# Four-step blocking of the recurrence's residual write, a repacked side-work timetable, and a batch-major regrouping of the cumulative stage

A Trainium2 kernel in Tile, reviewed for correctness before it was run.

## The reference

~~~python
import numpy as np
import jax
import jax.numpy as jnp
def _softmax(x, axis=-1):
    return jax.nn.softmax(x, axis=axis)
def _gelu(x):
    return jax.nn.gelu(x, approximate=True)
def _silu(x):
    return jax.nn.silu(x)
def _sigmoid(x):
    return jax.nn.sigmoid(x)
def _layernorm(x, axis=-1, eps=1e-05):
    m = jnp.mean(x, axis=axis, keepdims=True)
    v = jnp.var(x, axis=axis, keepdims=True)
    return (x - m) / jnp.sqrt(v + eps)
def _scatter_add(tgt, idx, src, axis=0):
    return tgt.at[idx].add(src)
def _segment_sum(src, seg, n):
    return jax.ops.segment_sum(src, seg, n)
kernel_name = 'mk_cond_resid_d4_seqx_r4_c06ce8'
def setup_inputs(seed: int=0):
    np.random.seed(seed)
    _w = jnp.asarray
    def _rec_inputs():
        import jax
        import jax.numpy as jnp
        _rk = jax.random.key(seed)
        x = 4.136e-05 + 0.9999 * jax.random.normal(jax.random.fold_in(_rk, 1), (32, 256, 256), jnp.float32)
        _lenS = 256 - jax.random.randint(jax.random.fold_in(_rk, 7), (32,), 0, max(1, 256 // 4) + 1, jnp.int32)
        _lenS2 = 256 - jax.random.randint(jax.random.fold_in(_rk, 8), (32,), 0, max(1, 256 // 4) + 1, jnp.int32)
        cond_1024 = -0.00608245 + 1.00131 * jax.random.normal(jax.random.fold_in(_rk, 11), (32, 256), jnp.float32)
        return (x, cond_1024)
    x, cond_1024 = _rec_inputs()
    def _L0_cond_setup():
        import jax, jax.numpy as jnp
        import numpy as np
        B, T, D_IN, V_IN, E = (64, 128, 256, 256, 256)
        key = jax.random.key(seed)
        ks = jax.random.split(key, 16)
        s = 0.01
        return {'video': jax.random.normal(ks[0], (B, V_IN), jnp.float32), 'seq': jax.random.normal(ks[1], (B, T, D_IN), jnp.float32), 'W_z': jax.random.normal(ks[2], (D_IN, E), jnp.float32) * s, 'U_z': jax.random.normal(ks[3], (E, E), jnp.float32) * s, 'C_z': jax.random.normal(ks[4], (V_IN, E), jnp.float32) * s, 'b_z': jnp.zeros((E,), jnp.float32), 'W_r': jax.random.normal(ks[5], (D_IN, E), jnp.float32) * s, 'U_r': jax.random.normal(ks[6], (E, E), jnp.float32) * s, 'C_r': jax.random.normal(ks[7], (V_IN, E), jnp.float32) * s, 'b_r': jnp.zeros((E,), jnp.float32), 'W': jax.random.normal(ks[8], (D_IN, E), jnp.float32) * s, 'U': jax.random.normal(ks[9], (E, E), jnp.float32) * s, 'C': jax.random.normal(ks[10], (V_IN, E), jnp.float32) * s, 'b': jnp.zeros((E,), jnp.float32)}
    _L0_cond_all = _L0_cond_setup()
    _L0_cond_in = {k: v for k, v in _L0_cond_all.items() if k in ('W_z', 'U_z', 'C_z', 'b_z', 'W_r', 'U_r', 'C_r', 'b_r', 'W', 'U', 'C', 'b')}
    del _L0_cond_all
    def _L1_cond_setup():
        import jax, jax.numpy as jnp
        import numpy as np
        LATENT = 256
        key = jax.random.key(seed)
        k1, k2, k3, k4 = jax.random.split(key, 4)
        B, T, D = (64, 128, LATENT)
        h_t = jax.random.normal(k1, (B, D), dtype=jnp.float32)
        z = jax.random.normal(k2, (B, T, D), dtype=jnp.float32)
        bound = 1.0 / np.sqrt(2 * D)
        W = jax.random.uniform(k3, (D, 2 * D), minval=-bound, maxval=bound, dtype=jnp.float32)
        b = jax.random.uniform(k4, (D,), minval=-bound, maxval=bound, dtype=jnp.float32)
        alpha = jnp.full((D,), 0.1, dtype=jnp.float32)
        return {'h_t': h_t, 'z': z, 'W': W, 'b': b, 'alpha': alpha}
    _L1_cond_all = _L1_cond_setup()
    _L1_cond_in = {k: v for k, v in _L1_cond_all.items() if k in ('W', 'b', 'alpha')}
    del _L1_cond_all
    def _L2_cond_setup():
        import jax, jax.numpy as jnp
        import numpy as np
        EPS = 1e-08
        key = jax.random.key(seed)
        ks = jax.random.split(key, 8)
        B, S, D, H = (8, 512, 256, 256)
        scale = 1.0 / np.sqrt(D)
        return {'input_seq': jax.random.normal(ks[0], (B, S, D), dtype=jnp.float32), 'initial_hidden': jax.random.normal(ks[1], (B, H), dtype=jnp.float32), 'W_f': jax.random.normal(ks[2], (H, D), dtype=jnp.float32) * scale, 'b_f': jnp.zeros((H,), dtype=jnp.float32), 'W_i': jax.random.normal(ks[3], (H, D), dtype=jnp.float32) * scale, 'b_i': jnp.zeros((H,), dtype=jnp.float32), 'W_h': jax.random.normal(ks[4], (H, D), dtype=jnp.float32) * scale, 'b_h': jnp.zeros((H,), dtype=jnp.float32)}
    _L2_cond_all = _L2_cond_setup()
    _L2_cond_in = {k: v for k, v in _L2_cond_all.items() if k in ('W_f', 'b_f', 'W_i', 'b_i', 'W_h', 'b_h')}
    del _L2_cond_all
    def _L3_cond_setup():
        import jax, jax.numpy as jnp
        import numpy as np
        RANK = 8
        LN_EPS = 1e-05
        key = jax.random.key(seed)
        ks = jax.random.split(key, 8)
        B, T, D = (16, 256, 256)
        A = 256
        I = 256
        OUT = D * RANK * 4
        s = 0.02
        return {'x': jax.random.normal(ks[0], (B, T, D), jnp.float32), 'ada_emb': jax.random.normal(ks[1], (B, A), jnp.float32), 'base_up': jax.random.normal(ks[2], (D, D), jnp.float32) * s, 'base_down': jax.random.normal(ks[3], (D, D), jnp.float32) * s, 'ln_gamma': jnp.ones((A,), jnp.float32), 'ln_beta': jnp.zeros((A,), jnp.float32), 'W1': jax.random.normal(ks[4], (A, I), jnp.float32) / np.sqrt(A), 'bias1': jnp.zeros((I,), jnp.float32), 'W2': jax.random.normal(ks[5], (I, OUT), jnp.float32) / np.sqrt(I), 'bias2': jnp.zeros((OUT,), jnp.float32)}
    _L3_cond_all = _L3_cond_setup()
    _L3_cond_in = {k: v for k, v in _L3_cond_all.items() if k in ('base_up', 'base_down', 'ln_gamma', 'ln_beta', 'W1', 'bias1', 'W2', 'bias2')}
    del _L3_cond_all
    return {'x': x, 'cond_1024': cond_1024, 'L0_cond_W_z': _L0_cond_in['W_z'], 'L0_cond_U_z': _L0_cond_in['U_z'], 'L0_cond_C_z': _L0_cond_in['C_z'], 'L0_cond_b_z': _L0_cond_in['b_z'], 'L0_cond_W_r': _L0_cond_in['W_r'], 'L0_cond_U_r': _L0_cond_in['U_r'], 'L0_cond_C_r': _L0_cond_in['C_r'], 'L0_cond_b_r': _L0_cond_in['b_r'], 'L0_cond_W': _L0_cond_in['W'], 'L0_cond_U': _L0_cond_in['U'], 'L0_cond_C': _L0_cond_in['C'], 'L0_cond_b': _L0_cond_in['b'], 'L1_cond_W': _L1_cond_in['W'], 'L1_cond_b': _L1_cond_in['b'], 'L1_cond_alpha': _L1_cond_in['alpha'], 'L2_cond_W_f': _L2_cond_in['W_f'], 'L2_cond_b_f': _L2_cond_in['b_f'], 'L2_cond_W_i': _L2_cond_in['W_i'], 'L2_cond_b_i': _L2_cond_in['b_i'], 'L2_cond_W_h': _L2_cond_in['W_h'], 'L2_cond_b_h': _L2_cond_in['b_h'], 'L3_cond_base_up': _L3_cond_in['base_up'], 'L3_cond_base_down': _L3_cond_in['base_down'], 'L3_cond_ln_gamma': _L3_cond_in['ln_gamma'], 'L3_cond_ln_beta': _L3_cond_in['ln_beta'], 'L3_cond_W1': _L3_cond_in['W1'], 'L3_cond_bias1': _L3_cond_in['bias1'], 'L3_cond_W2': _L3_cond_in['W2'], 'L3_cond_bias2': _L3_cond_in['bias2']}
def reference(x, cond_1024, L0_cond_W_z, L0_cond_U_z, L0_cond_C_z, L0_cond_b_z, L0_cond_W_r, L0_cond_U_r, L0_cond_C_r, L0_cond_b_r, L0_cond_W, L0_cond_U, L0_cond_C, L0_cond_b, L1_cond_W, L1_cond_b, L1_cond_alpha, L2_cond_W_f, L2_cond_b_f, L2_cond_W_i, L2_cond_b_i, L2_cond_W_h, L2_cond_b_h, L3_cond_base_up, L3_cond_base_down, L3_cond_ln_gamma, L3_cond_ln_beta, L3_cond_W1, L3_cond_bias1, L3_cond_W2, L3_cond_bias2):
    import jax
    import jax.numpy as jnp
    def _L0_cond_ref(video, seq, W_z, U_z, C_z, b_z, W_r, U_r, C_r, b_r, W, U, C, b):
        import jax, jax.numpy as jnp
        import numpy as np
        B, T, D_IN, V_IN, E = (64, 128, 256, 256, 256)
        vz = video @ C_z + b_z
        vr = video @ C_r + b_r
        vh = video @ C + b
        xz = jnp.einsum('btd,de->bte', seq, W_z)
        xr = jnp.einsum('btd,de->bte', seq, W_r)
        xh = jnp.einsum('btd,de->bte', seq, W)
        def step(h, xs):
            xzt, xrt, xht = xs
            z = jax.nn.sigmoid(xzt + h @ U_z + vz)
            r = jax.nn.sigmoid(xrt + h @ U_r + vr)
            hh = jnp.tanh(xht + r * h @ U + vh)
            h_new = (1.0 - z) * h + z * hh
            return (h_new, h_new)
        h0 = jnp.zeros((seq.shape[0], U.shape[0]), seq.dtype)
        xs = (jnp.swapaxes(xz, 0, 1), jnp.swapaxes(xr, 0, 1), jnp.swapaxes(xh, 0, 1))
        _, out_t = jax.lax.scan(step, h0, xs)
        return jnp.swapaxes(out_t, 0, 1)
    def _L1_cond_ref(h_t, z, W, b, alpha):
        import jax, jax.numpy as jnp
        import numpy as np
        LATENT = 256
        D = h_t.shape[-1]
        Wh = W[:, :D]
        Wz = W[:, D:]
        leak = 1.0 - alpha
        def step(h, z_t):
            gate = jax.nn.sigmoid(h @ Wh.T + z_t @ Wz.T + b)
            h_new = jnp.tanh(h * leak + gate * z_t)
            return (h_new, h_new)
        _, hs = jax.lax.scan(step, h_t, jnp.swapaxes(z, 0, 1))
        return jnp.swapaxes(hs, 0, 1)
    def _L2_cond_ref(input_seq, initial_hidden, W_f, b_f, W_i, b_i, W_h, b_h):
        import jax, jax.numpy as jnp
        import numpy as np
        EPS = 1e-08
        forget_gate = jax.nn.sigmoid(jnp.einsum('bsd,hd->bsh', input_seq, W_f) + b_f)
        input_gate = jax.nn.sigmoid(jnp.einsum('bsd,hd->bsh', input_seq, W_i) + b_i)
        gate_sum = forget_gate + input_gate + EPS
        forget_norm = forget_gate / gate_sum
        input_norm = input_gate / gate_sum
        candidate = jnp.einsum('bsd,hd->bsh', input_seq, W_h) + b_h
        new_info = input_norm * candidate
        log_ret = jnp.log(forget_norm + EPS)
        log_cumprod = jnp.cumsum(log_ret, axis=1)
        B, _, H = log_cumprod.shape
        padded = jnp.concatenate([jnp.zeros((B, 1, H), dtype=log_cumprod.dtype), log_cumprod], axis=1)
        scaling = jnp.exp(log_cumprod[:, -1:, :] - padded[:, :-1, :])
        hidden = jnp.cumsum(scaling * new_info, axis=1)
        hidden = hidden + jnp.exp(log_cumprod) * initial_hidden[:, None, :]
        return hidden
    def _L3_cond_ref(x, ada_emb, base_up, base_down, ln_gamma, ln_beta, W1, bias1, W2, bias2):
        import jax, jax.numpy as jnp
        import numpy as np
        RANK = 8
        LN_EPS = 1e-05
        B, T, D = x.shape
        R = RANK
        mu = jnp.mean(ada_emb, axis=-1, keepdims=True)
        var = jnp.mean(jnp.square(ada_emb - mu), axis=-1, keepdims=True)
        c = (ada_emb - mu) / jnp.sqrt(var + LN_EPS) * ln_gamma + ln_beta
        h = jax.nn.gelu(c @ W1 + bias1, approximate=False)
        w = h @ W2 + bias2
        a1, b1, a2, b2 = [t.reshape(B, D, R) for t in jnp.split(w, 4, axis=-1)]
        u = jnp.einsum('btd,bdr->btr', x, a2)
        mid = jnp.einsum('btd,dl->btl', x, base_down) + jnp.einsum('btr,blr->btl', u, b2)
        mid = jax.nn.gelu(mid, approximate=False)
        v = jnp.einsum('blr,btl->btr', b1, mid)
        out = jnp.einsum('btl,kl->btk', mid, base_up) + jnp.einsum('bkr,btr->btk', a1, v)
        return x + out
    x = x + _L0_cond_ref(cond_1024, x, L0_cond_W_z, L0_cond_U_z, L0_cond_C_z, L0_cond_b_z, L0_cond_W_r, L0_cond_U_r, L0_cond_C_r, L0_cond_b_r, L0_cond_W, L0_cond_U, L0_cond_C, L0_cond_b)
    x = x + _L1_cond_ref(cond_1024, x, L1_cond_W, L1_cond_b, L1_cond_alpha)
    x = x + _L2_cond_ref(x, cond_1024, L2_cond_W_f, L2_cond_b_f, L2_cond_W_i, L2_cond_b_i, L2_cond_W_h, L2_cond_b_h)
    x = x + _L3_cond_ref(x, cond_1024, L3_cond_base_up, L3_cond_base_down, L3_cond_ln_gamma, L3_cond_ln_beta, L3_cond_W1, L3_cond_bias1, L3_cond_W2, L3_cond_bias2)
    return x
_drawn_inputs = setup_inputs
def setup_inputs(seed=0):
    import zlib
    import numpy as np
    out = dict(_drawn_inputs(seed))
    spreads = {'L0_cond_b_z': (0.0, 2.0),
     'L0_cond_b_r': (0.0, 2.0),
     'L0_cond_b': (0.0, 0.1),
     'L1_cond_alpha': (0.10000000149011612, 0.6),
     'L2_cond_b_f': (0.0, 2.0),
     'L2_cond_b_i': (0.0, 2.0),
     'L2_cond_b_h': (0.0, 2.0),
     'L3_cond_ln_gamma': (1.0, 0.2),
     'L3_cond_ln_beta': (0.0, 0.1),
     'L3_cond_bias1': (0.0, 0.1),
     'L3_cond_bias2': (0.0, 0.1)}
    factors = {'L0_cond_W_z': 6.018,
     'L0_cond_U_z': 44.35,
     'L0_cond_C_z': 8.0,
     'L0_cond_W_r': 64.0,
     'L0_cond_U_r': 64.0,
     'L0_cond_C_r': 56.228,
     'L1_cond_b': 8.0,
     'L2_cond_W_f': 4.16,
     'L2_cond_W_i': 4.186,
     'L3_cond_base_up': 3.98,
     'L3_cond_base_down': 3.858,
     'L2_cond_W_h': 2.77}
    for name, (base, spread) in spreads.items():
        noise = np.random.default_rng([zlib.crc32(name.encode()), seed]).standard_normal(out[name].shape)
        drawn = base * np.exp(spread * noise) if base else spread * noise
        out[name] = jnp.asarray(drawn.astype(out[name].dtype))
    for name, factor in factors.items():
        out[name] = (out[name] * factor).astype(out[name].dtype)
    return out
~~~

## The kernel before

This version passed the check below.

~~~python
from contextlib import ExitStack
import concourse.bass as bass
import concourse.tile as tile
from concourse import mybir
from concourse.masks import make_identity
from concourse._compat import with_exitstack
FP = mybir.dt.float32
BF = mybir.dt.bfloat16
AF = mybir.ActivationFunctionType
ALU = mybir.AluOpType
AX = mybir.AxisListType
PSUM = bass.MemoryType.PSUM
P = 128
B = 32
T = 256
D = 256
NC = D // P
TB = 8
Q = 4
SQ = P // Q
S = D // Q
NB = T // TB
R = 8
GB = 4
NG = B // GB
EPS = 1e-8
VECS = ["l1_alpha", "b_f", "b_i", "b_c", "gamma", "beta", "bias1"]
@with_exitstack
def kernel_body(ctx: ExitStack, tc: tile.TileContext, a, out: bass.AP):
    nc = tc.nc
    const = ctx.enter_context(tc.tile_pool(name="const", bufs=1))
    big = ctx.enter_context(tc.tile_pool(name="big", bufs=1))
    def load_w(pool, name):
        w = pool.tile([P, NC, D], FP, name=f"w_{name}", tag=f"w_{name}")
        nc.sync.dma_start(out=w, in_=a[name].rearrange("(k p) e -> p k e", p=P))
        return w
    ident = const.tile([P, P], FP, name="ident")
    make_identity(nc, ident)
    ones = const.tile([P, T], FP, name="ones")
    nc.gpsimd.memset(ones, 1.0)
    eps_ln = const.tile([P, 1], FP, name="eps_ln")
    nc.gpsimd.memset(eps_ln, 1e-5)
    eps_log = const.tile([P, 1], FP, name="eps_log")
    nc.gpsimd.memset(eps_log, EPS)
    eps_sq = const.tile([P, 1], FP, name="eps_sq")
    nc.gpsimd.memset(eps_sq, EPS * EPS)
    condT = const.tile([P, NC, B], FP, name="condT")
    nc.sync.dma_start(out=condT, in_=a["condT"].rearrange("(k p) b -> p k b", p=P))
    vecs = const.tile([P, len(VECS), NC], FP, name="vecs")
    nc.sync.dma_start(out=vecs, in_=a["vecs"])
    def flat(x):
        return x.rearrange("p c b -> p (c b)")
    def vec(name, c):
        i = VECS.index(name)
        return vecs[:, i, c : c + 1]
    X2 = big.tile([P, NC, B, T], FP, name="X2")
    hyT = const.tile([P, NC, B], FP, name="hyT")
    dram = ctx.enter_context(tc.tile_pool(name="dram", bufs=1, space=bass.MemoryType.DRAM))
    w_ada = dram.tile([B, R * 4 * D], FP, name="w_ada")
    cum_w = []
    adapted = [dram.tile([GB, P, 2, NC * D], FP, name=f"adapted_{g}") for g in range(NG)]
    with ExitStack() as rec:
        rw = rec.enter_context(tc.tile_pool(name="rec_w", bufs=1))
        xp = rec.enter_context(tc.tile_pool(name="rec_x", bufs=3))
        sp = rec.enter_context(tc.tile_pool(name="rec_s", bufs=6))
        def load_wq(name, g):
            w = rw.tile([P, NC, Q, g * S], FP, name=f"w_{name}", tag=f"w_{name}")
            nc.sync.dma_start(out=w, in_=a[name].rearrange("(k p) j n -> p k j n", p=P))
            return w
        w_c = load_wq("C_rzh", 3)
        bias_rows = rw.tile([P, Q, 4 * S], FP, name="bias_rows")
        nc.sync.dma_start(
            out=bias_rows.rearrange("p j n -> p (j n)"), in_=a["bias_rows"].partition_broadcast(P)
        )
        w_x = load_wq("W_rzh", 3)
        xTs = {}
        def load_x(i):
            xTs[i] = xp.tile([P, NC, TB, B], FP, name=f"xT_{i}", tag="xT")
            nc.sync.dma_start(out=xTs[i], in_=a["xT"][:, i])
        load_x(0)
        w_urz = load_wq("U_rz", 2)
        w_uh = load_wq("U_h", 1)
        w_1z = load_wq("l1_Wz", 1)
        w_1h = load_wq("l1_Wh", 1)
        load_x(1)
        cond = rw.tile([B, D], FP, name="cond")
        nc.sync.dma_start(out=cond, in_=a["cond"])
        w_1 = load_w(rw, "W1")
        nw_urz = rw.tile([P, NC, Q, 2 * S], FP, name="nw_urz")
        nc.vector.tensor_scalar(nw_urz, w_urz, -1.0, None, ALU.mult)
        leak = rw.tile([P, NC, B], FP, name="leak")
        for e in range(NC):
            nc.vector.tensor_scalar(
                leak[:, e], ones[:, :B], vec("l1_alpha", e), None, ALU.subtract
            )
        eye4f = rw.tile([P, B], FP, name="eye4f")
        for s in range(1, Q):
            nc.vector.tensor_add(
                eye4f,
                ident[:, 0:B] if s == 1 else eye4f,
                ident[:, s * B : (s + 1) * B],
            )
        eye4 = rw.tile([P, B], BF, name="eye4")
        nc.vector.tensor_copy(eye4, eye4f)
        parts = rw.tile([P, Q, 4 * S], BF, name="parts")
        with ExitStack() as setup:
            vw = setup.enter_context(tc.tile_pool(name="set_v", bufs=1))
            pp = setup.enter_context(tc.tile_pool(name="set_ps", bufs=2, space=PSUM))
            v = vw.tile([P, Q, 4 * S], FP, name="v")
            for half in range(2):
                pv = pp.tile([P, 2, 3 * S], FP, name="pv", tag="pv")
                for s in range(Q):
                    for k in range(NC):
                        nc.tensor.matmul(
                            pv[s * B : (s + 1) * B].rearrange("p j n -> p (j n)"),
                            condT[:, k, :],
                            w_c[:, k, 2 * half : 2 * half + 2, :].rearrange("p j n -> p (j n)"),
                            start=(k == 0),
                            stop=(k == NC - 1),
                        )
                hs = slice(2 * half, 2 * half + 2)
                nc.vector.tensor_add(v[:, hs, 0 : 3 * S], pv, bias_rows[:, hs, 0 : 3 * S])
            nc.vector.tensor_copy(v[:, :, 3 * S :], bias_rows[:, :, 3 * S :])
            nc.vector.memset(parts, 0.0)
            part = vw.tile([P, Q, 4 * S], BF, name="part")
            for s in range(3):
                ss = slice(s * B, (s + 1) * B)
                nc.vector.tensor_copy(part, v)
                nc.vector.tensor_copy(parts[ss], part[ss])
                if s < 2:
                    nc.vector.tensor_sub(v, v, part)
            mu = rw.tile([B, 1], FP, name="mu")
            nc.vector.tensor_reduce(mu, cond, AX.X, ALU.add)
            nc.vector.tensor_scalar(mu, mu, 1.0 / D, None, ALU.mult)
            xc = rw.tile([B, D], FP, name="xc")
            nc.vector.tensor_scalar(xc, cond, mu, None, ALU.subtract)
            sq = rw.tile([B, D], FP, name="sq")
            nc.vector.tensor_mul(sq, xc, xc)
            var = rw.tile([B, 1], FP, name="var")
            nc.vector.tensor_reduce(var, sq, AX.X, ALU.add)
            sd = rw.tile([B, 1], FP, name="sd")
            nc.scalar.activation(sd, var, AF.Sqrt, bias=eps_ln[:B], scale=1.0 / D)
            rs = rw.tile([B, 1], FP, name="rs")
            nc.vector.reciprocal(rs, sd)
            cn = rw.tile([B, D], FP, name="cn")
            nc.vector.tensor_scalar(cn, xc, rs, None, ALU.mult)
            cT = rw.tile([P, NC, B], FP, name="cT")
            for k in range(NC):
                pt = pp.tile([P, B], FP, name="pt", tag="pt")
                nc.tensor.transpose(pt, cn[:, k * P : (k + 1) * P], ident[:B, :B])
                nc.vector.tensor_scalar(
                    cT[:, k, :], pt, vec("gamma", k), vec("beta", k), ALU.mult, ALU.add
                )
            for e in range(NC):
                ph = pp.tile([P, B], FP, name="ph", tag="pt")
                for k in range(NC):
                    nc.tensor.matmul(
                        ph,
                        w_1[:, k, e * P : (e + 1) * P],
                        cT[:, k, :],
                        start=(k == 0),
                        stop=(k == NC - 1),
                    )
                nc.scalar.activation(hyT[:, e, :], ph, AF.Gelu, bias=vec("bias1", e))
        pa = rec.enter_context(tc.tile_pool(name="rec_pa", bufs=2, space=PSUM))
        ax = rec.enter_context(tc.tile_pool(name="aux", bufs=2))
        px = rec.enter_context(tc.tile_pool(name="aux_ps", bufs=4, space=PSUM))
        down = load_w(rw, "base_down")
        up = load_w(rw, "base_upT")
        transfers, products, moves, additions = {}, {}, {}, {}
        def at(when, t, f, *args):
            when.setdefault(t, []).append((f, args))
        CH = 512
        NW = R * 4 * D // (Q * CH)
        def ada_weights(n, t):
            c0 = n * Q * CH
            tiles = {}
            def load():
                w2 = tiles["w2"] = ax.tile([P, NC, Q, CH], FP, name="w2", tag="w2")
                nc.sync.dma_start(
                    out=w2,
                    in_=a["W2"][:, :, c0 : c0 + Q * CH].rearrange("p k (j n) -> p k j n", j=Q),
                )
                b2 = tiles["b2"] = ax.tile([P, CH], FP, name="b2", tag="b2")
                for j in range(Q):
                    nc.sync.dma_start(
                        out=b2[j * B : (j + 1) * B],
                        in_=a["bias2"][c0 + j * CH : c0 + (j + 1) * CH].partition_broadcast(B),
                    )
            def multiply(k):
                if k == 0:
                    tiles["pw"] = px.tile([P, CH], FP, name="pw", tag="px")
                for j in range(Q):
                    nc.tensor.matmul(
                        tiles["pw"][j * B : (j + 1) * B],
                        hyT[:, k, :],
                        tiles["w2"][:, k, j, :],
                        start=(k == 0),
                        stop=(k == NC - 1),
                        skip_group_check=True,
                        tile_position=(0, j * B),
                    )
            def move(half):
                if half == 0:
                    tiles["wn"] = ax.tile([P, CH], FP, name="wn", tag="wn")
                hs = bass.ts(half, CH // 2)
                nc.scalar.copy(tiles["wn"][:, hs], tiles["pw"][:, hs])
            def add(half):
                wn, hs = tiles["wn"], bass.ts(half, CH // 2)
                nc.gpsimd.tensor_add(wn[:, hs], wn[:, hs], tiles["b2"][:, hs])
            def store():
                for j in range(Q):
                    nc.sync.dma_start(
                        out=w_ada[:, c0 + j * CH : c0 + (j + 1) * CH],
                        in_=tiles["wn"][j * B : (j + 1) * B],
                    )
            at(transfers, t - 12, load)
            for k in range(NC):
                at(products, t + k, multiply, k)
            for half in range(2):
                at(moves, t + 2 + half, move, half)
                at(additions, t + 3 + half, add, half)
            at(transfers, t + 5, store)
        A1, B1, A2, B2 = range(4)
        wbs = {}
        def ada_rows(g):
            wb = wbs[g] = ax.tile([P, 4, D], FP, name="wb", tag="wb")
            for j in range(GB):
                nc.sync.dma_start(
                    out=wb[j * SQ : j * SQ + R],
                    in_=w_ada[g * GB + j].rearrange("(r s d) -> r s d", s=4, d=D),
                )
        def ada_matrix(g, m, t):
            left, right, base = ((A2, B2, down), (B1, A1, up))[m]
            pws, ws = [], []
            def multiply(c):
                for j in range(GB):
                    if c == 0:
                        pws.append(px.tile([P, NC, D], FP, name="pw", tag="px"))
                    rows = slice(j * SQ, j * SQ + R)
                    nc.tensor.matmul(
                        pws[j][:, c, :],
                        wbs[g][rows, left, c * P : (c + 1) * P],
                        wbs[g][rows, right, :],
                        start=True,
                        stop=True,
                        tile_position=(j * SQ, 0),
                    )
            def move(c, j):
                if c == 0:
                    ws.append(ax.tile([P, NC, D], FP, name="wm", tag="wm", bufs=6))
                nc.scalar.copy(ws[j][:, c], pws[j][:, c])
            def add(c, j):
                nc.gpsimd.tensor_add(ws[j][:, c], ws[j][:, c], base[:, c])
            def store(j):
                nc.sync.dma_start(
                    out=adapted[g][j, :, m], in_=ws[j].rearrange("p c d -> p (c d)")
                )
            for c in range(NC):
                at(products, t + c, multiply, c)
                for j in range(GB):
                    at(moves, t + 1 + c * GB + j, move, c, j)
                    at(additions, t + 2 + c * GB + j, add, c, j)
            for j in range(GB):
                at(transfers, t + 3 + GB + j, store, j)
        def cum_weights():
            cum_w.extend(load_w(big, name) for name in ("W_f", "W_i", "W_c"))
        at(transfers, 1, cum_weights)
        for n in range(NW):
            ada_weights(n, 20 + 8 * n)
        for g in range(NG):
            at(transfers, 56 + 22 * g, ada_rows, g)
            for m in range(2):
                ada_matrix(g, m, 62 + 22 * g + 11 * m)
        assert max(*transfers, *products, *moves, *additions) < T
        def due(when, t):
            for f, args in when.get(t, ()):
                f(*args)
        def product(ps, cols, hT, w):
            for k in range(NC):
                for j in range(Q):
                    last = nc.tensor.matmul(
                        ps[j * B : (j + 1) * B, cols],
                        hT[:, k, :],
                        w[:, k, j, :],
                        start=False,
                        stop=False,
                        skip_group_check=True,
                        tile_position=(0, j * B),
                    )
            return last
        def after(later, earlier):
            tc.add_manual_dep(
                later.ins,
                earlier.ins.name,
                mybir.DependencyInfo(mybir.DependencyClass.Sync, mybir.DependencyReason.DATA),
                reason="a wait taken early",
            )
        def begin(tag, cols, steps):
            n = cols.stop - cols.start
            ps = pa.tile([P, 512], FP, name=f"p_{tag}", tag=f"p_{tag}")
            for j in range(Q):
                nc.tensor.matmul(
                    ps[j * B : (j + 1) * B, 0 : steps * n].rearrange("p (u n) -> p u n", n=n),
                    eye4,
                    parts[:, j, cols].unsqueeze(1).to_broadcast([P, steps, n]),
                    start=True,
                    stop=False,
                    skip_group_check=True,
                    tile_position=(0, j * B),
                )
            return ps
        U0, U1 = 2, 8
        def cols_0(t, first, last):
            at = t // 2 % U0 * 3 * S
            return slice(at + first * S, at + (last + 1) * S)
        def cols_1(s):
            return slice(s % U1 * S, (s % U1 + 1) * S)
        def step_tile(name, bufs=None):
            return sp.tile([P, NC, B], FP, name=name, tag=name, bufs=bufs)
        def turned(name, src):
            dst = step_tile(name)
            nc.vector.transpose(flat(dst), src)
            return dst
        def x_of(t):
            return xTs[t // TB][:, :, t % TB, :]
        p_0, p_1, x1s = {}, {}, {}
        def project(t):
            if t // 2 % U0 == 0:
                ps = begin("0", slice(0, 3 * S), U0)
                for u in range(U0):
                    p_0[t + 2 * u] = ps
            return product(p_0[t], cols_0(t, 0, 2), x_of(t), w_x)
        with tc.manual_schedule():
            hT = step_tile("hT_init")
            nc.vector.memset(hT, 0.0)
            zhT, h1T = hT, condT
            hlT = step_tile("hlT")
            nc.gpsimd.tensor_mul(hlT, condT, leak)
            project(0)
            late = None
            def finish_1():
                nonlocal h1T, hlT
                s, preT = late
                h1T = step_tile("h1T", 2)
                nc.scalar.activation(h1T, preT, AF.Tanh)
                if s + 1 < T:
                    hlT = step_tile("hlT")
                    nc.gpsimd.tensor_mul(hlT, h1T, leak)
                nc.gpsimd.tensor_add(X2[:, :, :, s], x1s.pop(s), h1T)
            for t in range(T + 1):
                s, run0, run1 = t - 1, t < T, t >= 1
                due(transfers, t)
                if run0 and t % TB == 0 and t // TB + 2 < NB:
                    load_x(t // TB + 2)
                if run0:
                    product(p_0[t], cols_0(t, 0, 1), zhT, w_urz)
                    r = sp.tile([P, S], FP, name="r", tag="r")
                    nc.scalar.activation(r, p_0[t][:, cols_0(t, 0, 0)], AF.Sigmoid)
                    z = sp.tile([P, S], FP, name="z", tag="z")
                    z_done = nc.scalar.activation(z, p_0[t][:, cols_0(t, 1, 1)], AF.Sigmoid)
                if late is not None:
                    finish_1()
                    late = None
                due(additions, t)
                if run1 and s % U1 == 0:
                    ps = begin("1", slice(3 * S, 4 * S), U1)
                    for u in range(U1):
                        p_1[s + u] = ps
                if run0:
                    if t + 1 < T:
                        after(project(t + 1), z_done)
                    rT = turned("rT", r)
                    rhT = step_tile("rhT")
                    nc.vector.tensor_mul(rhT, rT, hT)
                    product(p_0[t], cols_0(t, 2, 2), rhT, w_uh)
                    zT = turned("zT", z)
                    nkT = step_tile("nkT", 2)
                    nc.vector.scalar_tensor_tensor(nkT, zT, 1.0, hT, ALU.subtract, ALU.mult)
                if run1:
                    product(p_1[s], cols_1(s), x1s[s], w_1z)
                    product(p_1[s], cols_1(s), h1T, w_1h)
                due(products, t)
                if run0:
                    if t + 1 < T:
                        product(p_0[t + 1], cols_0(t + 1, 0, 1), nkT, nw_urz)
                    hh = sp.tile([P, S], FP, name="hh", tag="hh")
                    nc.scalar.activation(hh, p_0[t][:, cols_0(t, 2, 2)], AF.Tanh)
                    hhT = turned("hhT", hh)
                    zhT = step_tile("zhT")
                    nc.vector.tensor_mul(zhT, zT, hhT)
                    hT = step_tile("hT")
                    nc.vector.tensor_sub(hT, zhT, nkT)
                    x1s[t] = step_tile("x1T")
                    nc.gpsimd.tensor_add(x1s[t], x_of(t), hT)
                if run1:
                    gt = sp.tile([P, S], FP, name="gt", tag="gt")
                    nc.scalar.activation(gt, p_1[s][:, cols_1(s)], AF.Sigmoid)
                    gT = turned("gT", gt)
                    gzT = step_tile("gzT")
                    nc.vector.tensor_mul(gzT, gT, x1s[s])
                    preT = step_tile("preT")
                    nc.gpsimd.tensor_add(preT, gzT, hlT)
                    late = s, preT
                due(moves, t)
            finish_1()
    gp = ctx.enter_context(tc.tile_pool(name="cum_g", bufs=2))
    ap = ctx.enter_context(tc.tile_pool(name="ad", bufs=4))
    pp = ctx.enter_context(tc.tile_pool(name="cum_ps", bufs=2, space=PSUM))
    def product(tag, w, e, rhs):
        ps = pp.tile([P, 512], FP, name=f"ps_{tag}", tag=f"ps_{tag}")
        for k in range(NC):
            nc.tensor.matmul(
                ps,
                w[:, k, e * P : (e + 1) * P],
                rhs[:, k],
                start=(k == 0),
                stop=(k == NC - 1),
            )
        return ps
    w_f, w_i, w_c = cum_w
    def group_tile(name, bufs=None, cols=T):
        return gp.tile([P, NC, GB, cols], FP, name=name, tag=name, bufs=bufs)
    fs, ss, ms, ccs, ws = {}, {}, {}, {}, {}
    def gates(g, q, e):
        if q == e == 0:
            fs[g], ss[g], ms[g] = group_tile("f"), group_tile("s"), group_tile("m", 3)
        def part(x):
            return x[:, e, 2 * q : 2 * q + 2, :].rearrange("p b t -> p (b t)")
        f, s, m = part(fs[g]), part(ss[g]), part(ms[g])
        b0 = g * GB + 2 * q
        rhs = X2[:, :, b0 : b0 + 2, :].rearrange("p c b t -> p c (b t)")
        nc.scalar.activation(f, product("f", w_f, e, rhs), AF.Sigmoid, bias=vec("b_f", e))
        nc.scalar.activation(m, product("i", w_i, e, rhs), AF.Sigmoid, bias=vec("b_i", e))
        nc.gpsimd.tensor_add(s, f, m)
        pc = product("c", w_c, e, rhs)
        nc.vector.scalar_tensor_tensor(m, pc, vec("b_c", e), m, ALU.add, ALU.mult)
        nc.vector.scalar_tensor_tensor(f, s, EPS, f, ALU.mult, ALU.add)
    def logs(g):
        for e in range(NC):
            nc.scalar.activation(fs[g][:, e], fs[g][:, e], AF.Ln, bias=eps_sq)
            nc.scalar.activation(ss[g][:, e], ss[g][:, e], AF.Ln, bias=eps_log)
    def sums(g, b):
        if b == 0:
            ccs[g], ws[g] = group_tile("cc", cols=T + 1), group_tile("w")
            nc.gpsimd.memset(ccs[g][:, :, :, 0:1], 0.0)
        for e in range(NC):
            nc.vector.tensor_tensor_scan(
                ccs[g][:, e, b, 1 : T + 1], fs[g][:, e, b], ss[g][:, e, b], 0.0,
                ALU.add, ALU.subtract,
            )
        nc.gpsimd.tensor_add(ws[g][:, :, b], ccs[g][:, :, b, 0:T], ss[g][:, :, b])
    def exps(g, b):
        for e in range(NC):
            w, cc = ws[g][:, e, b], ccs[g][:, e, b]
            nc.scalar.activation(w, w, AF.Exp, bias=cc[:, T : T + 1], scale=-1.0)
        cc = ccs[g][:, :, b, 1 : T + 1]
        nc.scalar.activation(cc, cc, AF.Exp)
    def hidden(g, b):
        row = g * GB + b
        w, m = ws[g][:, :, b], ms[g][:, :, b]
        nc.vector.tensor_mul(m, m, w)
        for e in range(NC):
            nc.vector.tensor_tensor_scan(w[:, e], ones, m[:, e], 0.0, ALU.mult, ALU.add)
        for e in range(NC):
            nc.vector.scalar_tensor_tensor(
                w[:, e],
                ccs[g][:, e, b, 1 : T + 1],
                condT[:, e, row : row + 1],
                w[:, e],
                ALU.mult,
                ALU.add,
            )
        nc.gpsimd.tensor_add(X2[:, :, row, :], X2[:, :, row, :], w)
    matrices, mids = {}, {}
    def load_matrices(row):
        wt = matrices[row] = ap.tile([P, 2, NC, D], FP, name="wt", tag="wt")
        nc.sync.dma_start(
            out=wt.rearrange("p m c d -> p m (c d)"), in_=adapted[row // GB][row % GB]
        )
    def times(row, m, src):
        ps = pp.tile([P, NC, T], FP, name="ps_l3", tag="ps_l3")
        for e in range(NC):
            for k in range(NC):
                nc.tensor.matmul(
                    ps[:, e, :],
                    matrices[row][:, m, k, e * P : (e + 1) * P],
                    src[:, k, :],
                    start=(k == 0),
                    stop=(k == NC - 1),
                )
        return ps
    def middle(row):
        ps = times(row, 0, X2[:, :, row, :])
        mids[row] = ap.tile([P, NC, T], FP, name="mid", tag="mid", bufs=5)
        nc.scalar.activation(mids[row], ps, AF.Gelu)
    def last(row):
        ps = times(row, 1, mids.pop(row))
        y = ap.tile([P, NC, T], FP, name="y", tag="y")
        nc.vector.tensor_add(y, ps, X2[:, :, row, :])
        nc.sync.dma_start(out=out[:, row], in_=y)
    with tc.manual_schedule():
        for i in range(NG + 2):
            new, old, done = i < NG, 0 <= i - 1 < NG, 0 <= i - 2
            rows = range((i - 2) * GB, (i - 1) * GB)
            if done:
                for row in rows:
                    load_matrices(row)
            for b in range(GB):
                if new:
                    gates(i, b // NC, b % NC)
                if done:
                    hidden(i - 2, b)
            if done:
                for row in rows:
                    middle(row)
            if old:
                for b in range(GB):
                    sums(i - 1, b)
            nc.scalar.preload_act_table_set("natural_log_exp_and_others")
            if new:
                logs(i)
            if old:
                for b in range(GB):
                    exps(i - 1, b)
            if done:
                for row in rows:
                    last(row)
def _laid_out(v):
    import numpy as np
    v = {k: np.asarray(x) for k, x in v.items()}
    packed = [
        v["L1_cond_alpha"], v["L2_cond_b_f"], v["L2_cond_b_i"], v["L2_cond_b_h"],
        v["L3_cond_ln_gamma"], v["L3_cond_ln_beta"], v["L3_cond_bias1"],
    ]
    w1 = v["L1_cond_W"].T
    w2 = v["L3_cond_W2"].reshape(NC, P, 4, D, R).transpose(1, 0, 4, 2, 3)
    def quarters(*ws):
        cut = [w.reshape(*w.shape[:-1], NC, Q, SQ) for w in ws]
        x = np.stack(cut, axis=-4)
        x = np.moveaxis(x, -2, -4)
        return x.reshape(*x.shape[:-4], Q, len(ws) * S)
    named = {
        "xT": v["x"].reshape(B, NB, TB, NC, P).transpose(4, 1, 3, 2, 0),
        "cond": v["cond_1024"],
        "condT": v["cond_1024"].T,
        "vecs": np.stack(packed).reshape(len(VECS), NC, P).transpose(2, 0, 1),
        "C_rzh": quarters(v["L0_cond_C_r"], v["L0_cond_C_z"], v["L0_cond_C"]),
        "W_rzh": quarters(v["L0_cond_W_r"], v["L0_cond_W_z"], v["L0_cond_W"]),
        "U_rz": quarters(v["L0_cond_U_r"], v["L0_cond_U_z"]),
        "U_h": quarters(v["L0_cond_U"]),
        "l1_Wz": quarters(w1[D:]), "l1_Wh": quarters(w1[:D]),
        "bias_rows": quarters(
            v["L0_cond_b_r"], v["L0_cond_b_z"], v["L0_cond_b"], v["L1_cond_b"]
        ).reshape(-1),
        "W_f": v["L2_cond_W_f"].T, "W_i": v["L2_cond_W_i"].T, "W_c": v["L2_cond_W_h"].T,
        "base_down": v["L3_cond_base_down"], "base_upT": v["L3_cond_base_up"].T,
        "W1": v["L3_cond_W1"],
        "W2": w2.reshape(P, NC, R * 4 * D),
        "bias2": v["L3_cond_bias2"].reshape(4, D, R).transpose(2, 0, 1).reshape(-1),
    }
    return {k: np.ascontiguousarray(x) for k, x in named.items()}
def kernel(**inputs):
    import numpy as np
    import concourse.bacc as bacc
    from concourse.bass_utils import run_bass_kernel_spmd
    nc = bacc.Bacc("TRN2", target_bir_lowering=False, num_devices=1)
    arrays, args = {}, {}
    for name, x in _laid_out(inputs).items():
        arrays[f"in_{name}_dram"] = x
        args[name] = nc.dram_tensor(
            f"in_{name}_dram", x.shape, mybir.dt.from_np(x.dtype), kind="ExternalInput"
        ).ap()
    out = nc.dram_tensor("out_0_dram", (P, B, NC, T), FP, kind="ExternalOutput").ap()
    with tile.TileContext(nc) as tc:
        kernel_body(tc, args, out)
    r = run_bass_kernel_spmd(nc, [arrays], core_ids=[0])
    y = np.asarray(r.results[0]["out_0_dram"]).reshape(P, B, NC, T)
    return np.ascontiguousarray(y.transpose(1, 3, 2, 0)).reshape(B, T, D)
~~~

## The change

The change relieves GpSimd. During the recurrence, `x1T` and `h1T` are collected in blocks of `XB` = 4 steps and added into `X2` once per block, and the side work for the adapted matrices is packed by `piece` into the steps that have no block add. In the cumulative stage the group tiles become batch-major, so one scan covers both halves of D with the mask `anew` resetting the sum. Several additions move from GpSimd to the Vector engine, and `hidden`, `sums`, `exps` and `last` are interleaved for better overlap.

~~~diff
--- before.py
+++ after.py
@@ -22,8 +22,9 @@
 NB = T // TB
 R = 8
 GB = 4
 NG = B // GB
+XB = 4
 EPS = 1e-8
 VECS = ["l1_alpha", "b_f", "b_i", "b_c", "gamma", "beta", "bias1"]
 @with_exitstack
 def kernel_body(ctx: ExitStack, tc: tile.TileContext, a, out: bass.AP):
@@ -35,10 +36,13 @@
         nc.sync.dma_start(out=w, in_=a[name].rearrange("(k p) e -> p k e", p=P))
         return w
     ident = const.tile([P, P], FP, name="ident")
     make_identity(nc, ident)
-    ones = const.tile([P, T], FP, name="ones")
+    ones = const.tile([P, B], FP, name="ones")
     nc.gpsimd.memset(ones, 1.0)
+    anew = const.tile([P, NC, T], FP, name="anew")
+    nc.gpsimd.memset(anew, 1.0)
+    nc.gpsimd.memset(anew[:, :, 0:1], 0.0)
     eps_ln = const.tile([P, 1], FP, name="eps_ln")
     nc.gpsimd.memset(eps_ln, 1e-5)
     eps_log = const.tile([P, 1], FP, name="eps_log")
     nc.gpsimd.memset(eps_log, EPS)
@@ -90,9 +94,9 @@
         nc.vector.tensor_scalar(nw_urz, w_urz, -1.0, None, ALU.mult)
         leak = rw.tile([P, NC, B], FP, name="leak")
         for e in range(NC):
             nc.vector.tensor_scalar(
-                leak[:, e], ones[:, :B], vec("l1_alpha", e), None, ALU.subtract
+                leak[:, e], ones, vec("l1_alpha", e), None, ALU.subtract
             )
         eye4f = rw.tile([P, B], FP, name="eye4f")
         for s in range(1, Q):
             nc.vector.tensor_add(
@@ -169,8 +173,17 @@
         up = load_w(rw, "base_upT")
         transfers, products, moves, additions = {}, {}, {}, {}
         def at(when, t, f, *args):
             when.setdefault(t, []).append((f, args))
+        def piece(first, move, add, *args):
+            t = max(first, piece.next)
+            while t % XB == 1:
+                t += 1
+            at(moves, t - 1, move, *args)
+            at(additions, t, add, *args)
+            piece.next = t + 1
+            return t
+        piece.next = 0
         CH = 512
         NW = R * 4 * D // (Q * CH)
         def ada_weights(n, t):
             c0 = n * Q * CH
@@ -216,12 +229,11 @@
                     )
             at(transfers, t - 12, load)
             for k in range(NC):
                 at(products, t + k, multiply, k)
-            for half in range(2):
-                at(moves, t + 2 + half, move, half)
-                at(additions, t + 3 + half, add, half)
-            at(transfers, t + 5, store)
+            done = [piece(t + 2, move, add, half) for half in range(2)]
+            at(transfers, done[-1] + 1, store)
+            return done[-1] + 1
         A1, B1, A2, B2 = range(4)
         wbs = {}
         def ada_rows(g):
             wb = wbs[g] = ax.tile([P, 4, D], FP, name="wb", tag="wb")
@@ -257,22 +269,25 @@
                     out=adapted[g][j, :, m], in_=ws[j].rearrange("p c d -> p (c d)")
                 )
             for c in range(NC):
                 at(products, t + c, multiply, c)
+            for c in range(NC):
                 for j in range(GB):
-                    at(moves, t + 1 + c * GB + j, move, c, j)
-                    at(additions, t + 2 + c * GB + j, add, c, j)
-            for j in range(GB):
-                at(transfers, t + 3 + GB + j, store, j)
+                    done = piece(t + 1 + c, move, add, c, j)
+                    if c == NC - 1:
+                        at(transfers, done + 1, store, j)
+            return done
         def cum_weights():
             cum_w.extend(load_w(big, name) for name in ("W_f", "W_i", "W_c"))
         at(transfers, 1, cum_weights)
+        t = 20
         for n in range(NW):
-            ada_weights(n, 20 + 8 * n)
+            t = ada_weights(n, t) + 1
         for g in range(NG):
-            at(transfers, 56 + 22 * g, ada_rows, g)
+            at(transfers, t + 1 if g == 0 else t - 8, ada_rows, g)
+            t += 8 if g == 0 else 0
             for m in range(2):
-                ada_matrix(g, m, 62 + 22 * g + 11 * m)
+                t = ada_matrix(g, m, t)
         assert max(*transfers, *products, *moves, *additions) < T
         def due(when, t):
             for f, args in when.get(t, ()):
                 f(*args)
@@ -323,9 +338,15 @@
             nc.vector.transpose(flat(dst), src)
             return dst
         def x_of(t):
             return xTs[t // TB][:, :, t % TB, :]
-        p_0, p_1, x1s = {}, {}, {}
+        p_0, p_1, x1s, h1s = {}, {}, {}, {}
+        def of_block(blocks, name, t):
+            if t % XB == 0:
+                blocks[t // XB] = sp.tile([P, NC, XB, B], FP, name=name, tag=name, bufs=3)
+            return blocks[t // XB][:, :, t % XB, :]
+        def x1T_of(t):
+            return x1s[t // XB][:, :, t % XB, :]
         def project(t):
             if t // 2 % U0 == 0:
                 ps = begin("0", slice(0, 3 * S), U0)
                 for u in range(U0):
@@ -341,14 +362,18 @@
             late = None
             def finish_1():
                 nonlocal h1T, hlT
                 s, preT = late
-                h1T = step_tile("h1T", 2)
+                h1T = of_block(h1s, "h1T", s)
                 nc.scalar.activation(h1T, preT, AF.Tanh)
                 if s + 1 < T:
                     hlT = step_tile("hlT")
                     nc.gpsimd.tensor_mul(hlT, h1T, leak)
-                nc.gpsimd.tensor_add(X2[:, :, :, s], x1s.pop(s), h1T)
+                if s % XB == XB - 1:
+                    x1, h1 = (
+                        x[s // XB].rearrange("p c t b -> p c b t") for x in (x1s, h1s)
+                    )
+                    nc.gpsimd.tensor_add(X2[:, :, :, s + 1 - XB : s + 1], x1, h1)
             for t in range(T + 1):
                 s, run0, run1 = t - 1, t < T, t >= 1
                 due(transfers, t)
                 if run0 and t % TB == 0 and t // TB + 2 < NB:
@@ -377,9 +402,9 @@
                     zT = turned("zT", z)
                     nkT = step_tile("nkT", 2)
                     nc.vector.scalar_tensor_tensor(nkT, zT, 1.0, hT, ALU.subtract, ALU.mult)
                 if run1:
-                    product(p_1[s], cols_1(s), x1s[s], w_1z)
+                    product(p_1[s], cols_1(s), x1T_of(s), w_1z)
                     product(p_1[s], cols_1(s), h1T, w_1h)
                 due(products, t)
                 if run0:
                     if t + 1 < T:
@@ -390,16 +415,15 @@
                     zhT = step_tile("zhT")
                     nc.vector.tensor_mul(zhT, zT, hhT)
                     hT = step_tile("hT")
                     nc.vector.tensor_sub(hT, zhT, nkT)
-                    x1s[t] = step_tile("x1T")
-                    nc.gpsimd.tensor_add(x1s[t], x_of(t), hT)
+                    nc.gpsimd.tensor_add(of_block(x1s, "x1T", t), x_of(t), hT)
                 if run1:
                     gt = sp.tile([P, S], FP, name="gt", tag="gt")
                     nc.scalar.activation(gt, p_1[s][:, cols_1(s)], AF.Sigmoid)
                     gT = turned("gT", gt)
                     gzT = step_tile("gzT")
-                    nc.vector.tensor_mul(gzT, gT, x1s[s])
+                    nc.vector.tensor_mul(gzT, gT, x1T_of(s))
                     preT = step_tile("preT")
                     nc.gpsimd.tensor_add(preT, gzT, hlT)
                     late = s, preT
                 due(moves, t)
@@ -416,63 +440,63 @@
                 rhs[:, k],
                 start=(k == 0),
                 stop=(k == NC - 1),
             )
-        return ps
+        return ps.rearrange("p (b t) -> p b t", t=T)
     w_f, w_i, w_c = cum_w
     def group_tile(name, bufs=None, cols=T):
-        return gp.tile([P, NC, GB, cols], FP, name=name, tag=name, bufs=bufs)
+        return gp.tile([P, GB, NC, cols], FP, name=name, tag=name, bufs=bufs)
     fs, ss, ms, ccs, ws = {}, {}, {}, {}, {}
     def gates(g, q, e):
         if q == e == 0:
             fs[g], ss[g], ms[g] = group_tile("f"), group_tile("s"), group_tile("m", 3)
         def part(x):
-            return x[:, e, 2 * q : 2 * q + 2, :].rearrange("p b t -> p (b t)")
+            return x[:, 2 * q : 2 * q + 2, e, :]
         f, s, m = part(fs[g]), part(ss[g]), part(ms[g])
         b0 = g * GB + 2 * q
         rhs = X2[:, :, b0 : b0 + 2, :].rearrange("p c b t -> p c (b t)")
         nc.scalar.activation(f, product("f", w_f, e, rhs), AF.Sigmoid, bias=vec("b_f", e))
         nc.scalar.activation(m, product("i", w_i, e, rhs), AF.Sigmoid, bias=vec("b_i", e))
-        nc.gpsimd.tensor_add(s, f, m)
+        nc.vector.tensor_add(s, f, m)
+        nc.vector.scalar_tensor_tensor(f, s, EPS, f, ALU.mult, ALU.add)
         pc = product("c", w_c, e, rhs)
         nc.vector.scalar_tensor_tensor(m, pc, vec("b_c", e), m, ALU.add, ALU.mult)
-        nc.vector.scalar_tensor_tensor(f, s, EPS, f, ALU.mult, ALU.add)
     def logs(g):
-        for e in range(NC):
-            nc.scalar.activation(fs[g][:, e], fs[g][:, e], AF.Ln, bias=eps_sq)
-            nc.scalar.activation(ss[g][:, e], ss[g][:, e], AF.Ln, bias=eps_log)
+        for q in range(GB // 2):
+            for x, eps in ((fs[g], eps_sq), (ss[g], eps_log)):
+                x = x[:, 2 * q : 2 * q + 2].rearrange("p b c t -> p (b c t)")
+                nc.scalar.activation(x, x, AF.Ln, bias=eps)
     def sums(g, b):
         if b == 0:
             ccs[g], ws[g] = group_tile("cc", cols=T + 1), group_tile("w")
             nc.gpsimd.memset(ccs[g][:, :, :, 0:1], 0.0)
         for e in range(NC):
             nc.vector.tensor_tensor_scan(
-                ccs[g][:, e, b, 1 : T + 1], fs[g][:, e, b], ss[g][:, e, b], 0.0,
+                ccs[g][:, b, e, 1 : T + 1], fs[g][:, b, e], ss[g][:, b, e], 0.0,
                 ALU.add, ALU.subtract,
             )
-        nc.gpsimd.tensor_add(ws[g][:, :, b], ccs[g][:, :, b, 0:T], ss[g][:, :, b])
+        nc.vector.tensor_add(ws[g][:, b], ccs[g][:, b, :, 0:T], ss[g][:, b])
     def exps(g, b):
         for e in range(NC):
-            w, cc = ws[g][:, e, b], ccs[g][:, e, b]
+            w, cc = ws[g][:, b, e], ccs[g][:, b, e]
             nc.scalar.activation(w, w, AF.Exp, bias=cc[:, T : T + 1], scale=-1.0)
-        cc = ccs[g][:, :, b, 1 : T + 1]
+        cc = ccs[g][:, b, :, 1 : T + 1]
         nc.scalar.activation(cc, cc, AF.Exp)
     def hidden(g, b):
         row = g * GB + b
-        w, m = ws[g][:, :, b], ms[g][:, :, b]
+        w, m = ws[g][:, b], ms[g][:, b]
         nc.vector.tensor_mul(m, m, w)
-        for e in range(NC):
-            nc.vector.tensor_tensor_scan(w[:, e], ones, m[:, e], 0.0, ALU.mult, ALU.add)
+        nc.vector.tensor_tensor_scan(flat(w), flat(anew), flat(m), 0.0, ALU.mult, ALU.add)
         for e in range(NC):
             nc.vector.scalar_tensor_tensor(
                 w[:, e],
-                ccs[g][:, e, b, 1 : T + 1],
+                ccs[g][:, b, e, 1 : T + 1],
                 condT[:, e, row : row + 1],
                 w[:, e],
                 ALU.mult,
                 ALU.add,
             )
-        nc.gpsimd.tensor_add(X2[:, :, row, :], X2[:, :, row, :], w)
+        nc.vector.tensor_add(X2[:, :, row, :], X2[:, :, row, :], w)
     matrices, mids = {}, {}
     def load_matrices(row):
         wt = matrices[row] = ap.tile([P, 2, NC, D], FP, name="wt", tag="wt")
         nc.sync.dma_start(
@@ -506,26 +530,26 @@
             if done:
                 for row in rows:
                     load_matrices(row)
             for b in range(GB):
+                if done:
+                    hidden(i - 2, b)
                 if new:
                     gates(i, b // NC, b % NC)
-                if done:
-                    hidden(i - 2, b)
             if done:
                 for row in rows:
                     middle(row)
-            if old:
-                for b in range(GB):
-                    sums(i - 1, b)
             nc.scalar.preload_act_table_set("natural_log_exp_and_others")
             if new:
                 logs(i)
-            if old:
-                for b in range(GB):
+            for b in range(GB):
+                if old:
+                    sums(i - 1, b)
                     exps(i - 1, b)
+                if done and b >= 2:
+                    last(rows[b - 2])
             if done:
-                for row in rows:
+                for row in rows[2:]:
                     last(row)
 def _laid_out(v):
     import numpy as np
     v = {k: np.asarray(x) for k, x in v.items()}
~~~

## The check

The check is the build for the chip, then a run in the instruction-level simulator with its race detector on. The run must end, and the outputs must be finite and agree with the reference within bounds. The ways it can end:

A. it passes
B. a data race: two accesses to the same memory (SBUF, PSUM or DRAM) that nothing orders, a PSUM bank conflict among them
C. a semaphore race: a wait that different increments can meet, or an increment or clear that is not ordered with a wait and can change what the wait sees
D. deadlock or hang: instructions wait on each other for ever, whether the build finds the cycle, the simulator stops, or the run times out
E. NaN or inf turns up in an output or on the way
F. wrong values: finite, but they differ from the reference by more than the check allows
G. a read of memory that was never written or still holds another tile's data, or an access out of bounds
H. the build refuses the kernel: no space, an operand or instruction that the hardware rules do not allow, or a check of the builder such as low-precision accumulation
I. the chip stops the program with an error

## The review, before the run

**SBUF space, recurrence phase (least trusted).** `const`, `big`, `rec_w`, `rec_x`, `rec_s` and `aux` are all open at once. Bytes per partition after the change:
- `const`: `ident` 512, `ones` 128, `anew` 2048, `condT` 256, `hyT` 256, `vecs` 56, three eps tiles 12. About 3268.
- `big`: `X2` 65536 plus three 2048 weights. 71680.
- `rec_w`: quartered weights 22528, `bias_rows` 4096, `cond` 1024, `W1` 2048, `nw_urz` 4096, `leak`/`eye4f`/`eye4` 448, `parts` 2048, `xc`/`sq`/`cn`/`cT` 3328, `down`/`up` 4096. About 43712.
- `rec_x`: 3 × 2048 = 6144.
- `rec_s`: 15 tags × 6 × 256 = 23040, `nkT` 512, `x1T` 3 × 1024, `h1T` 3 × 1024. 29696.
- `aux`: `w2` 32768, `b2` 4096, `wn` 4096, `wb` 8192, `wm` 12288. 61440.

The sum is about 215940 bytes, or 210.9 KiB. The Trainium skill's SBUF page gives 224 KiB active and about 208 KiB (212992 bytes) usable after the DMA-descriptor scratch. The excess is near 2.9 KB.

The old version summed to about 210692 bytes, which fits with roughly 2.3 KB spare. The change adds 1152 in `const` and 4096 in `rec_s`: `x1T` goes from 1536 to 3072 and `h1T` from 512 to 3072. Nothing is trimmed elsewhere. Counting `hT_init` as one slot instead of six recovers only 1280, which is not enough. The setup pool `set_v` is closed before `aux` opens and is already left out.

**SBUF, second phase.** `cum_g` 90176 plus `ad` 34816 plus about 75 KB is roughly 200 KB, which fits. PSUM stays at 8 banks in each phase.

**Slot reuse in the timetable.** `ada_weights` starts at 20, 25, 30, 36, so loads fall at 8, 13, 18, 24. With two `w2` slots, load 2 (step 18) waits for products at step 21 and `b2` adds through step 23. Load 3 (step 24) waits for step 26 and adds at 27 and 28. The sync queue stalls, but those products and adds need only x blocks loaded by step 16. The old code already had such a wait: the third `b2` load at step 24 preceded the first tile's add at step 24. No cycle.

**Order of side work.** `piece` puts the move at t−1 and the add at t, and the product for that half is in the same step or earlier, before `due(moves, t)`. Stores come one step after the add. Matrices start at 49 and take about 21.3 steps per group, ending near 221 < 256, so the assert holds. `px` is fully moved at `done-1` before the next products at `done`. `wm` with 6 slots and `wb` with 2 are safe.

**Blocks.** `x1T` block k is written in steps 4k..4k+3 and last read in step 4k+5. Its slot is rewritten from 4k+12. `h1T` is written in 4k+2..4k+5, with at least the same margin. The final `finish_1()` handles s = 255, so every column of `X2` is written. The block add has three free dimensions, which matches the three 3-D patterns that the Trainium skill's DVE scalar-operand page gives for tensor_tensor.

**Cumulative stage.** `flat(w)`, `flat(anew)` and `flat(m)` are contiguous 512-element rows. `anew` is 0 at each half's first column, so the finite running sum resets. `part` gives [P, 2, T], matching the reshaped PSUM result. `logs` rows are contiguous 1024.

Slots for `f`, `s`, `cc`, `w` (2) and `m` (3) free one iteration ahead. `last` covers rows 0 and 1 inside the loop and rows 2 and 3 after it, once each.

**Races, numerics.** Dependencies come from tile accesses, and no raw semaphores appear. `Ln` arguments remain positive and the formulas are unchanged.

The only suspicion left open is space.

Chances: A 27, B 2, C 1, D 4, E 1, F 2, G 1, H 61, I 1.

Forecast: H.

## The result

The version was refused by the build.

~~~text
ValueError: Not enough space for pool "aux" with 60 kb per partition, max_allocated=0 in MemoryType.SB. There was 56.75 kb per partition left
  Pool allocated at kernel.py:170
  line 600, in kernel: kernel_body(tc, args, out)
~~~

## The repair

A later version passed the same check. Against the failing version:

~~~diff
--- before.py
+++ after.py
@@ -189,7 +189,7 @@
             c0 = n * Q * CH
             tiles = {}
             def load():
-                w2 = tiles["w2"] = ax.tile([P, NC, Q, CH], FP, name="w2", tag="w2")
+                w2 = tiles["w2"] = ax.tile([P, NC, Q, CH], FP, name="w2", tag="w2", bufs=1)
                 nc.sync.dma_start(
                     out=w2,
                     in_=a["W2"][:, :, c0 : c0 + Q * CH].rearrange("p k (j n) -> p k j n", j=Q),
@@ -227,7 +227,7 @@
                         out=w_ada[:, c0 + j * CH : c0 + (j + 1) * CH],
                         in_=tiles["wn"][j * B : (j + 1) * B],
                     )
-            at(transfers, t - 12, load)
+            at(transfers, t - 7, load)
             for k in range(NC):
                 at(products, t + k, multiply, k)
             done = [piece(t + 2, move, add, half) for half in range(2)]
@@ -281,7 +281,7 @@
         at(transfers, 1, cum_weights)
         t = 20
         for n in range(NW):
-            t = ada_weights(n, t) + 1
+            t = ada_weights(n, t) + 5
         for g in range(NG):
             at(transfers, t + 1 if g == 0 else t - 8, ada_rows, g)
             t += 8 if g == 0 else 0
~~~

## Which parts matter

Each of these was run through the same check:

- only the part of the repair at lines 192 to 192 (from `w2 = tiles["w2"] = ax.tile([P, NC, Q, CH], FP, name="w2", tag="w2")`) of the failing version: passed the check
- only the part of the repair at lines 230 to 230 (from `at(transfers, t - 12, load)`) of the failing version: was refused by the build, as before
- only the part of the repair at lines 284 to 284 (from `t = ada_weights(n, t) + 1`) of the failing version: was refused by the build, as before

## Why

**The fault.** The pools open together during the recurrence need more bytes per partition than the build has to give. The pool it names, `aux`, did not change. The growth is in pools counted before it.

**What `aux` asks for.** With `bufs=2` as the pool's default:
- `w2` is [P, 2, 4, 512] in fp32, 16384 bytes, twice: 32768.
- `b2` and `wn` are 2048 bytes each, twice: 8192 together.
- `wb` is 4096, twice: 8192.
- `wm` is 2048 with `bufs=6`: 12288.

The sum is 61440 bytes, exactly the "60 kb per partition" of the message. The message says 56.75 kb was left, so the build falls 3.25 KiB short.

**What the change added.**
- `ones` shrank from [P, T] to [P, B], 1024 to 128 bytes. The new `anew` costs 2048. Together they add 1152.
- `x1T` went from six slots of 256 bytes to three blocks of 1024: plus 1536.
- `h1T` went from two slots of 256 to three blocks of 1024: plus 2560.

That is 5248 bytes, or 5.125 KiB. Taking it back from the message's figures, the old version had about 61.875 KiB left for the same 60, a spare of some 1.9 KiB. The new growth uses that up and goes 3.25 KiB past it. The new line in `of_block`, `name=name, tag=name, bufs=3`, and the `anew` tile are therefore the direct cause.

`down`, `up` and the three cumulative weights are created after `aux` is opened, but in the older pools `rw` and `big`. The figures only fit if those tiles are counted in their pools from the start.

**The repair.** The line that removes the fault is `bufs=1` on `w2`. It takes 16384 bytes from `aux`, which becomes 45056 bytes, or 44 KiB, against 56.75 available. Run alone, it passed. It is a real cure, because the demand falls.

The other two lines, `at(transfers, t - 7, load)` and `t = ada_weights(n, t) + 5`, change no tile. Each alone was refused as before. They suit the single slot: the first two tiles start at steps 20 and 29, so the second load falls at step 22, just after the first tile's products at 20 and 21. Under the failing timetable the second load comes at step 13 and, with one slot, must wait on the sync queue for the product at step 21. The run of the `w2` line alone kept that timetable and passed, so the check does not need the other two. Any gain in time from them is not shown.

Shrinking the blocks instead is less direct. Two slots each for `x1T` and `h1T` would save only 2048 bytes, less than the shortfall (not run).

**Not settled.** The message does not print the ceiling or the size of each pool. The review's tally with a 212992-byte limit leaves 58492 bytes for `aux`, while the tool says 56.75 kb, or 58112. The 380-byte gap is not itemised. The four small tiles `mu`, `var`, `sd` and `rs`, and rounding of small tiles, may be part of it.

## On a chip

The build stops before any program exists, so nothing runs on a chip, but the refusal is about real on-chip memory. The Trainium skill's SBUF page gives 224 KiB per partition, about 208 KiB of it usable after the DMA-descriptor scratch; if that is also the build's ceiling, by the message's shortfall the layout would need about 211.25 KiB, more than that scratch leaves. What that would do to this kernel on a chip is not shown.

## The review in hindsight

The review was right, in both letter and place. The deciding step was to add up every pool open at once in the recurrence, and then compare old and new: "The change adds 1152 in `const` and 4096 in `rec_s`". Those 5248 bytes are the whole difference between a passing and a refused build. Its `aux` figure of 61440 is exactly the tool's 60 kb.

It also tested one of its own assumptions, the slot count of `hT_init`, and found that 1280 bytes could not close the gap.

One small flaw is real. The tally of `rec_w` leaves out the [B, 1] tiles `mu`, `var`, `sd` and `rs`, and that of `const` takes tiny tiles at their bare size. Its excess of "near 2.9 KB" is 380 bytes below the 3.25 KiB the message implies. For a forecast of refusal the error did no harm, since the omitted tiles add to the demand; in a tally meant to show that a layout fits, it would lie on the unsafe side.

## What to carry to other kernels

When a change turns per-step tiles into blocks or adds a constant mask, multiply each tile's bytes by its `bufs` and add up every pool open at that moment. A version that fits may have under 2 KiB to spare, and the pool named in the refusal can be one that did not change. Count tiles created late in the code in the pool they belong to. Look for the saving in the largest multi-buffered tile first: dropping one slot of `w2` freed 16 KiB, about five times what was missing. Then check that each wait for the remaining slot can still be met.
